# Layer-3 layernorm scales computed in batches of three chunks instead of four, with a short last batch and a new place for the scale step in the vector engine's loop

A Trainium2 kernel in raw Bass, reviewed for correctness before it was run.

## The reference

~~~python
import numpy as np
import jax
import jax.numpy as jnp
def _softmax(x, axis=-1):
    return jax.nn.softmax(x, axis=axis)
def _gelu(x):
    return jax.nn.gelu(x, approximate=True)
def _silu(x):
    return jax.nn.silu(x)
def _sigmoid(x):
    return jax.nn.sigmoid(x)
def _layernorm(x, axis=-1, eps=1e-5):
    m = jnp.mean(x, axis=axis, keepdims=True)
    v = jnp.var(x, axis=axis, keepdims=True)
    return (x - m) / jnp.sqrt(v + eps)
def _scatter_add(tgt, idx, src, axis=0):
    return tgt.at[idx].add(src)
def _segment_sum(src, seg, n):
    return jax.ops.segment_sum(src, seg, n)
kernel_name = 'mk_adj_preln_d4_adj_64_6379af'
def setup_inputs(seed: int = 0):
    np.random.seed(seed)
    _w = jnp.asarray
    def _rec_inputs():
        import jax
        import jax.numpy as jnp
        _gk = jax.random.key(seed)
        x = -0.006082 + 1.001 * jax.random.normal(jax.random.fold_in(_gk, 1), (128, 128, 64), jnp.float32)
        _a = jax.random.bernoulli(jax.random.fold_in(_gk, 2), 0.0625, (128, 128, 128))
        _a = jnp.logical_or(_a, jnp.swapaxes(_a, -1, -2))
        _a = jnp.logical_or(_a, jnp.eye(128, dtype=bool))
        _af = _a.astype(jnp.float32)
        _af = _af * jax.random.uniform(jax.random.fold_in(_gk, 3), (128, 128, 128), jnp.float32, 0.05, 4.42607)
        adj = _af
        _nm = jnp.ones((128, 128), dtype=bool)
        nodemask = jnp.where(_nm, 1.0, 0.0).astype(jnp.float32)
        return x, adj, nodemask
    x, adj, nodemask = _rec_inputs()
    def _L0_gnn_setup():
        import jax, jax.numpy as jnp
        import numpy as np
        key = jax.random.key(seed)
        ks = jax.random.split(key, 6)
        B, N, F, H, O = (2, 512, 64, 192, 64)
        x = jax.random.normal(ks[0], (B, N, F), dtype=jnp.float32)
        adj = jax.random.normal(ks[1], (B, N, N), dtype=jnp.float32)
        W1 = jax.random.normal(ks[2], (2 * F, H), dtype=jnp.float32) * (1.0 / np.sqrt(2 * F))
        b1 = jax.random.normal(ks[3], (H,), dtype=jnp.float32) * 0.02
        W2 = jax.random.normal(ks[4], (H, O), dtype=jnp.float32) * (1.0 / np.sqrt(H))
        b2 = jax.random.normal(ks[5], (O,), dtype=jnp.float32) * 0.02
        return {'x': x, 'adj': adj, 'W1': W1, 'b1': b1, 'W2': W2, 'b2': b2}
    _L0_gnn_all = _L0_gnn_setup()
    _L0_gnn_in = {k: v for k, v in _L0_gnn_all.items() if k in ('W1', 'b1', 'W2', 'b2', )}
    del _L0_gnn_all
    def _L1_gnn_setup():
        import jax, jax.numpy as jnp
        import numpy as np
        NORM = 1.0
        def _glorot(key, shape):
            fan_in, fan_out = shape
            lim = float(np.sqrt(6.0 / (fan_in + fan_out)))
            return jax.random.uniform(key, shape, jnp.float32, -lim, lim)
        def _gcn_layer(h, adj, W, b):
            msg = h @ W + b
            agg = jnp.einsum('bij,bjd->bid', adj, msg) / NORM
            return jax.nn.relu(agg)
        key = jax.random.key(seed)
        ks = jax.random.split(key, 12)
        B, N = (8, 2048)
        latent, hidden, out_dim = (64, 128, 64)
        inp = {'latent_features': jax.random.normal(ks[0], (B, N, latent), jnp.float32), 'adjacency_matrix': jax.random.uniform(ks[1], (B, N, N), jnp.float32), 'node_mask': jnp.ones((B, N, 1), jnp.float32), 'W0': _glorot(ks[2], (latent, hidden)), 'b0': jnp.zeros((hidden,), jnp.float32), 'W1': _glorot(ks[3], (hidden, hidden)), 'b1': jnp.zeros((hidden,), jnp.float32), 'W2': _glorot(ks[4], (hidden, hidden)), 'b2': jnp.zeros((hidden,), jnp.float32), 'Wout': _glorot(ks[5], (hidden, out_dim)), 'bout': jnp.zeros((out_dim,), jnp.float32)}
        return inp
    _L1_gnn_all = _L1_gnn_setup()
    _L1_gnn_in = {k: v for k, v in _L1_gnn_all.items() if k in ('W0', 'b0', 'W1', 'b1', 'W2', 'b2', 'Wout', 'bout', )}
    del _L1_gnn_all
    def _L2_gnn_setup():
        import jax, jax.numpy as jnp
        import numpy as np
        B, N, D_IN, D_OUT = (16, 2048, 64, 64)
        BN_EPS = 1e-05
        key = jax.random.key(seed)
        k_x, k_adj, k_len, k_w = jax.random.split(key, 4)
        x = jax.random.normal(k_x, (B, N, D_IN), dtype=jnp.float32)
        adj_matrix = jax.random.uniform(k_adj, (B, N, N), dtype=jnp.float32)
        lengths = jax.random.randint(k_len, (B,), N // 2, N + 1)
        mask = (jnp.arange(N)[None, :] < lengths[:, None]).astype(jnp.float32)
        weight = jax.random.normal(k_w, (D_IN, D_OUT), dtype=jnp.float32) * np.sqrt(2.0 / (D_IN + D_OUT))
        bias = jnp.zeros((D_OUT,), dtype=jnp.float32)
        gamma = jnp.ones((D_OUT,), dtype=jnp.float32)
        beta = jnp.zeros((D_OUT,), dtype=jnp.float32)
        return {'x': x, 'adj_matrix': adj_matrix, 'mask': mask, 'weight': weight, 'bias': bias, 'gamma': gamma, 'beta': beta}
    _L2_gnn_all = _L2_gnn_setup()
    _L2_gnn_in = {k: v for k, v in _L2_gnn_all.items() if k in ('weight', 'bias', 'gamma', 'beta', )}
    del _L2_gnn_all
    def _L3_gnn_setup():
        import jax, jax.numpy as jnp
        import numpy as np
        B, N, H = (4, 512, 64)
        key = jax.random.key(seed)
        ks = jax.random.split(key, 11)
        s = 0.05
        return {'t': jnp.float32(0.5), 'h': jax.random.normal(ks[0], (B, N, H), dtype=jnp.float32), 'adjacency': jax.random.uniform(ks[1], (B, N, N), dtype=jnp.float32), 'W1': jax.random.normal(ks[2], (2 * H, H), dtype=jnp.float32) * s, 'b1': jax.random.normal(ks[3], (H,), dtype=jnp.float32) * s, 'W2': jax.random.normal(ks[4], (H, H), dtype=jnp.float32) * s, 'b2': jax.random.normal(ks[5], (H,), dtype=jnp.float32) * s, 'E1': jax.random.normal(ks[6], (2 * H, H), dtype=jnp.float32) * s, 'be1': jax.random.normal(ks[7], (H,), dtype=jnp.float32) * s, 'E2': jax.random.normal(ks[8], (H, 1), dtype=jnp.float32) * s, 'be2': jax.random.normal(ks[9], (1,), dtype=jnp.float32) * s}
    _L3_gnn_all = _L3_gnn_setup()
    _L3_gnn_in = {k: v for k, v in _L3_gnn_all.items() if k in ('t', 'W1', 'b1', 'W2', 'b2', 'E1', 'be1', 'E2', 'be2', )}
    del _L3_gnn_all
    return {
        "x": x,
        "adj": adj,
        "nodemask": nodemask,
        "L0_gnn_W1": _L0_gnn_in["W1"],
        "L0_gnn_b1": _L0_gnn_in["b1"],
        "L0_gnn_W2": _L0_gnn_in["W2"],
        "L0_gnn_b2": _L0_gnn_in["b2"],
        "L1_gnn_W0": _L1_gnn_in["W0"],
        "L1_gnn_b0": _L1_gnn_in["b0"],
        "L1_gnn_W1": _L1_gnn_in["W1"],
        "L1_gnn_b1": _L1_gnn_in["b1"],
        "L1_gnn_W2": _L1_gnn_in["W2"],
        "L1_gnn_b2": _L1_gnn_in["b2"],
        "L1_gnn_Wout": _L1_gnn_in["Wout"],
        "L1_gnn_bout": _L1_gnn_in["bout"],
        "L2_gnn_weight": _L2_gnn_in["weight"],
        "L2_gnn_bias": _L2_gnn_in["bias"],
        "L2_gnn_gamma": _L2_gnn_in["gamma"],
        "L2_gnn_beta": _L2_gnn_in["beta"],
        "L3_gnn_t": _L3_gnn_in["t"],
        "L3_gnn_W1": _L3_gnn_in["W1"],
        "L3_gnn_b1": _L3_gnn_in["b1"],
        "L3_gnn_W2": _L3_gnn_in["W2"],
        "L3_gnn_b2": _L3_gnn_in["b2"],
        "L3_gnn_E1": _L3_gnn_in["E1"],
        "L3_gnn_be1": _L3_gnn_in["be1"],
        "L3_gnn_E2": _L3_gnn_in["E2"],
        "L3_gnn_be2": _L3_gnn_in["be2"],
    }
def reference(x, adj, nodemask, L0_gnn_W1, L0_gnn_b1, L0_gnn_W2, L0_gnn_b2, L1_gnn_W0, L1_gnn_b0, L1_gnn_W1, L1_gnn_b1, L1_gnn_W2, L1_gnn_b2, L1_gnn_Wout, L1_gnn_bout, L2_gnn_weight, L2_gnn_bias, L2_gnn_gamma, L2_gnn_beta, L3_gnn_t, L3_gnn_W1, L3_gnn_b1, L3_gnn_W2, L3_gnn_b2, L3_gnn_E1, L3_gnn_be1, L3_gnn_E2, L3_gnn_be2):
    import jax
    import jax.numpy as jnp
    def _L0_gnn_ref(x, adj, W1, b1, W2, b2):
        import jax, jax.numpy as jnp
        import numpy as np
        F = x.shape[-1]
        mask = (adj > 0.0).astype(x.dtype)
        W1a, W1b = (W1[:F], W1[F:])
        xj_proj = x @ W1a
        diff = x[:, :, None, :] - x[:, None, :, :]
        h = jax.nn.relu(xj_proj[:, :, None, :] + diff @ W1b + b1)
        hm = jnp.einsum('bjkh,bjk->bjh', h, mask)
        deg = jnp.sum(mask, axis=-1)
        return hm @ W2 + deg[..., None] * b2
    def _L1_gnn_ref(latent_features, adjacency_matrix, node_mask, W0, b0, W1, b1, W2, b2, Wout, bout):
        import jax, jax.numpy as jnp
        import numpy as np
        NORM = 1.0
        def _glorot(key, shape):
            fan_in, fan_out = shape
            lim = float(np.sqrt(6.0 / (fan_in + fan_out)))
            return jax.random.uniform(key, shape, jnp.float32, -lim, lim)
        def _gcn_layer(h, adj, W, b):
            msg = h @ W + b
            agg = jnp.einsum('bij,bjd->bid', adj, msg) / NORM
            return jax.nn.relu(agg)
        h = _gcn_layer(latent_features, adjacency_matrix, W0, b0)
        h = _gcn_layer(h, adjacency_matrix, W1, b1)
        h = _gcn_layer(h, adjacency_matrix, W2, b2)
        return (h @ Wout + bout) * node_mask
    def _L2_gnn_ref(x, adj_matrix, mask, weight, bias, gamma, beta):
        import jax, jax.numpy as jnp
        import numpy as np
        B, N, D_IN, D_OUT = (16, 2048, 64, 64)
        BN_EPS = 1e-05
        y = jnp.matmul(adj_matrix, x) + x
        y = jnp.matmul(y, weight) + bias
        norm = jnp.linalg.norm(y, axis=2, keepdims=True)
        y = y / jnp.maximum(norm, 1e-12)
        m = mask[..., None]
        cnt = jnp.sum(mask)
        mean = jnp.sum(y * m, axis=(0, 1)) / cnt
        var = jnp.sum((y - mean) ** 2 * m, axis=(0, 1)) / cnt
        y = ((y - mean) / jnp.sqrt(var + BN_EPS) * gamma + beta) * m
        return jax.nn.relu(y)
    def _L3_gnn_ref(t, h, adjacency, W1, b1, W2, b2, E1, be1, E2, be2):
        import jax, jax.numpy as jnp
        import numpy as np
        B, N, H = (4, 512, 64)
        messages = jnp.einsum('bij,bjh->bih', adjacency, h)
        node_in = jnp.concatenate([h, messages], axis=-1)
        dh = jnp.tanh(node_in @ W1 + b1) @ W2 + b2
        hd = h.shape[-1]
        pi = h @ E1[:hd]
        pj = h @ E1[hd:]
        eh = jnp.tanh(pi[:, :, None, :] + pj[:, None, :, :] + be1)
        edge_updates = (eh @ E2)[..., 0] + be2[0]
        _ = adjacency + edge_updates
        return dh
    h = jnp.maximum(_layernorm(x, axis=-1), 0.0)
    x = x + _L0_gnn_ref(h, adj, L0_gnn_W1, L0_gnn_b1, L0_gnn_W2, L0_gnn_b2)
    h = jnp.maximum(_layernorm(x, axis=-1), 0.0)
    x = x + _L1_gnn_ref(h, adj, nodemask[..., None], L1_gnn_W0, L1_gnn_b0, L1_gnn_W1, L1_gnn_b1, L1_gnn_W2, L1_gnn_b2, L1_gnn_Wout, L1_gnn_bout)
    h = jnp.maximum(_layernorm(x, axis=-1), 0.0)
    x = x + _L2_gnn_ref(h, adj, nodemask, L2_gnn_weight, L2_gnn_bias, L2_gnn_gamma, L2_gnn_beta)
    h = jnp.maximum(_layernorm(x, axis=-1), 0.0)
    x = x + _L3_gnn_ref(L3_gnn_t, h, adj, L3_gnn_W1, L3_gnn_b1, L3_gnn_W2, L3_gnn_b2, L3_gnn_E1, L3_gnn_be1, L3_gnn_E2, L3_gnn_be2)
    return x
_drawn_inputs = setup_inputs
def setup_inputs(seed=0):
    import zlib
    import numpy as np
    out = dict(_drawn_inputs(seed))
    spreads = {'L1_gnn_b0': (0.0, 0.1),
     'L1_gnn_b1': (0.0, 0.755),
     'L1_gnn_b2': (0.0, 0.8),
     'L1_gnn_bout': (0.0, 0.8),
     'L2_gnn_bias': (0.0, 0.8),
     'L2_gnn_gamma': (1.0, 0.6),
     'L2_gnn_beta': (0.0, 0.8)}
    factors = {'L0_gnn_b1': 3.298,
     'L2_gnn_weight': 8.0,
     'L3_gnn_W1': 8.0,
     'L3_gnn_b1': 8.0,
     'L3_gnn_W2': 8.0,
     'L3_gnn_b2': 8.0}
    for name, (base, spread) in spreads.items():
        noise = np.random.default_rng([zlib.crc32(name.encode()), seed]).standard_normal(out[name].shape)
        drawn = base * np.exp(spread * noise) if base else spread * noise
        out[name] = jnp.asarray(drawn.astype(out[name].dtype))
    for name, factor in factors.items():
        out[name] = (out[name] * factor).astype(out[name].dtype)
    return out
~~~

## The kernel before

This version passed the check below.

Parts that the change does not touch are left out, as marked.

~~~python
import concourse.bass as bass
from concourse import mybir
from contextlib import ExitStack
F32 = mybir.dt.float32
F16 = mybir.dt.float16
I32 = mybir.dt.int32
ALU = mybir.AluOpType
ACT = mybir.ActivationFunctionType
AX = mybir.AxisListType
def gnn_stack_kernel(nc, a, out):
    B, N, F = a["x"].shape
    H = a["L0_gnn_W2"].shape[0]
    D1 = a["L1_gnn_W0"].shape[1]
    GS = 4
    NG = B // GS
    NI = NG // 2
    SU = 4
    SC = 2 * SU
    SS = 3
    SB = 2
    SW = 256
    MAXR = -(-N // SC)
    MINC = 2
    NC = MAXR - MINC
    MAXC = MAXR
    WHOLE = 1.5 * 2.0 ** 23
    EPS = 1e-5
    KEY = 257.0
    XC = 512
    NXC = B * F // XC
    GX = XC // F
    ctx = ExitStack()
    with ctx:
        def sb(name, shape, dt=F32):
            return ctx.enter_context(nc.sbuf_tensor(name, shape, dt))
        def sem(name):
            return ctx.enter_context(nc.semaphore(name))
# ... lines 38 to 84 left out
        bn6 = sb("bn6", [N, B, 6])
        var = sb("var", [N, B])
        dif = sb("dif", [N, B])
        msum = sb("msum", [N, B])
        std = sb("std", [N, B])
        rstd = sb("rstd", [N, B])
        nmr = sb("nmr", [N, B])
# ... lines 92 to 94 left out
        CH = SC * N
# ... lines 96 to 99 left out
        def place(size):
            places[0] += size
            assert places[0] <= 2 * (B * F + 4 * XC)
            return work[:, places[0] - size:places[0]]
        onehot = place(2 * CH)
        onehot2 = place(SS * N)
# ... lines 106 to 139 left out
        SLOT = (1, 2, 4, 5)
# ... lines 141 to 146 left out
        slots = ctx.enter_context(nc.psum_tensor("slot_banks", [N, 4 * 512], F32))
        bank = [slots[:, n * 512:(n + 1) * 512] for n in range(4)]
        bank += [ctx.enter_context(nc.psum_tensor(f"bank{n}", [N, 512], F32)) for n in range(4, 8)]
# ... lines 150 to 172 left out
        def row(ap, n):
            return ap.rearrange("(a n) -> a n", a=1)
        def spread(ap, n):
            return ap.unsqueeze(0).broadcast_to([N, n])
        loads0 = [
            (w1a[:, :], a["L0_gnn_W1"][0:F, :]), (w1b[:, :], a["L0_gnn_W1"][F:2 * F, :]),
# ... lines 179 to 200 left out
        ALL_W = 16 * len(loads)
        def load_adj(eng, g, p):
            eng.dma_start(adj_in[:, p, :].rearrange("i (b j) -> i b j", j=N), adj_v[:, ds(GS * g, GS), :])\
               .then_inc(s_adj[p], 16)
        every = slice(0, B)
        halves = (slice(0, B // 2), slice(B // 2, B))
        most, last_ones = slice(0, 3 * B // 4), slice(3 * B // 4, B)
        def layernorm_std(act, n, cols=every):
            act.wait_ge(s_var64, n)
            nc.scalar.activation(std[:, cols], var[:, cols], ACT.Sqrt, bias=eps_col[:, 0:1], scale=1.0 / F)\
              .then_inc(s_std, 1)
        def layernorm_var(dve, n, cols=every):
# ... lines 213 to 215 left out
            v.tensor_tensor(dif[:, cols], m0, m1, ALU.subtract)
            v.tensor_tensor(var[:, cols], q0, q1, ALU.add).then_inc(s_lnstep, 1)
            dve.wait_ge(s_lnstep, 2 * n - 1)
            v.scalar_tensor_tensor(out=dif[:, cols], in0=dif[:, cols], scalar=F / 4.0, in1=dif[:, cols],
                                   op0=ALU.mult, op1=ALU.mult).then_inc(s_lnstep, 1)
            dve.wait_ge(s_lnstep, 2 * n)
            v.tensor_tensor(var[:, cols], var[:, cols], dif[:, cols], ALU.add).then_inc(s_var64, 1)
        def layernorm_rstd(dve, n, cols=every):
            v = nc.vector
            dve.wait_ge(s_std, n)
            v.reciprocal(rstd[:, cols], std[:, cols]).then_inc(s_rstd, 1)
            dve.wait_ge(s_rstd, n)
            v.scalar_tensor_tensor(out=nmr[:, cols], in0=msum[:, cols], scalar=-0.5, in1=rstd[:, cols],
# ... lines 229 to 232 left out
        def stats(b):
            return nc.vector.bn_stats(bn6[:, ds(b, 1), :].rearrange("p a t -> p (a t)"), x[:, ds(b * F, F)])
        s_adjTp = sem("adj_transposed")
        s_sg = sem("sign_made")
# ... lines 237 to 280 left out
        def unit(pair, first, count):
            return slots[:, pair * SU * SW:(pair + 1) * SU * SW].rearrange("p (t c) -> p t c", c=SW)[:, first:first + count, 0:H]
        def known(v):
            return isinstance(v, int)
        def pe_adj(pe, g, p, use):
            pe.wait_ge(s_adj[p], use * 16 + 16)
# ... lines 287 to 318 left out
        def pe_host_ranks(pe, g, p):
# ... lines 320 to 324 left out
            for q in range(GS):
                cols = slice(q * N, (q + 1) * N)
                nc.tensor.matmul(pA3[:, cols], rankT[:, cols], host[:, p, cols], start=False, stop=(q == GS - 1))
            for q in range(GS):
                cols = slice(q * N, (q + 1) * N)
                last = nc.tensor.matmul(pH[:, cols], host[:, p, cols], ident16[:, :], start=True, stop=True)
            last.then_inc(s_hr, 1)
# ... lines 332 to 360 left out
        def pe_seeds(pair, count, node, q):
            for t in range(0, count, SB):
                for e, part in enumerate((ac_hi, ac_lo)):
                    n = SB if e == 0 else min(SB, count - t)
                    nc.tensor.matmul(unit(pair, t, n), node, part[:, q, 0:H].unsqueeze(1).broadcast_to([N, n, H]),
                                     start=(e == 0), stop=False)
        def pe_gathers(pair, count, hot, q, seeded=True):
            for t in range(count):
                for e, part in enumerate((ac_hi, ac_lo)):
                    last = nc.tensor.matmul(unit(pair, t, 1), hot(t), part[:, q, H:2 * H].unsqueeze(1),
                                            start=False, stop=(e == 1 and (t % SB == SB - 1 or t == count - 1)),
                                            skip_group_check=not seeded)
            return last
        def pe_half(pe, k, q, at, cnt, seed):
            pair = (q + k) % 2
# ... lines 376 to 384 left out
        def pe_slots(pe, b, g, u, q, regs, first_done, halfway, between):
            cnt, prev, pos, later = regs
            def next_chunk():
                pe.reg_mov(prev, cnt)
                pe.reg_add(cnt, cnt, 1)
                pe.reg_alu(pos, pos, CH, ALU.bitwise_xor)
                return pe.snap(pos, min_val=0, max_val=CH)
            pe.wait_ge(s_lo, b + 1)
            pe.wait_ge(s_n, g + 1)
# ... lines 394 to 429 left out
        def group_of(b, g, u, q, back):
            r = q - back
            if 0 <= r < GS:
                return g, u, r
            return (g - 1, 1 - u, r + GS) if r < 0 else (g + 1, 1 - u, r - GS)
        def act_adj(act, g, p):
            act.wait_ge(s_adjTp, g + 1)
# ... lines 437 to 456 left out
        def act_rank_nodes(act, g):
            act.wait_ge(s_rkT, g + 1)
            act.wait_ge(s_first, g + 1)
            for q in range(GS):
                cols = slice(q * N, (q + 1) * N)
                last = nc.scalar.activation(rankT[:, cols], pA3[:, cols], ACT.Identity, bias=shift[:, q:q + 1])
            last.then_inc(s_rankT, 1)
# ... lines 464 to 587 left out
        def dve_half(k, q):
            sums = acc[:, q, :].rearrange("p (t h) -> p t h", t=SU)
            nc.vector.scalar_tensor_tensor(out=sums, in0=unit((q + k) % 2, 0, SU), scalar=0.0, in1=sums,
                                           op0=ALU.min, op1=ALU.add).then_inc(s_free[k], 1)
        def dve_slots(dve, b, g, u, q, regs, gap, halfway, middle, beside, summed, late):
            cnt, prev, pos, old, count_reg = regs
# ... lines 594 to 657 left out
        with nc.Block() as block:
# ... lines 659 to 730 left out
            def _(act):
                for dst, src in loads0:
                    act.dma_start(dst, src).then_inc(s_w0, 16)
                act.wait_ge(s_const, 1)
                nc.scalar.activation(std[:, 0:1], eps_col[:, 0:1], ACT.Sqrt)
                act_adj(act, 0, 0)
                act_rank(act, 0, 0, 0, SC)
# ... lines 738 to 951 left out
        ST = 7
# ... lines 953 to 961 left out
        def l1_bank(u, st):
            return bank[4 * u + (2 if st == ST - 1 else st % 2)]
        def norm_graph(s_done, u, b, q, last):
            ins = nc.scalar.activation(hn[:, u, SLOT[q] * F:(SLOT[q] + 1) * F], x[:, ds((b + q) * F, F)], ACT.Relu,
# ... lines 966 to 968 left out
        def grp(u, i):
            return 2 * i + u
        with nc.Block() as block:
            @block.tensor
            def _(pe):
# ... lines 974 to 978 left out
                with pe.Fori(0, NI) as i:
                    for st in range(ST):
                        for u in range(2):
# ... lines 982 to 989 left out
                            for q in range(GS if st != 1 else 0):
                                cols = slice(q * N, (q + 1) * N)
                                if st == 0:
                                    last = nc.tensor.matmul(ps[0:F + 1, cols], h1[:, u, q, :],
# ... lines 994 to 1040 left out
            def _(dve):
# ... lines 1042 to 1047 left out
                def pair_stats(i, first, count):
                    for e in range(first, first + count):
                        last = stats(2 * GS * i + e)
                    return last
                def group_pair(i, before):
                    for st in (2, 4):
# ... lines 1054 to 1072 left out
                          .then_inc(s_c1[u], 1)
                    for u in range(2):
                        dve.wait_ge(s_c1[u], ST * i + ST)
                        nc.vector.tensor_tensor(up3[u], up3[u],
                                                nm[:, ds(GS * grp(u, i), GS)].unsqueeze(2).broadcast_to([N, GS, F]),
                                                ALU.mult).then_inc(s_t1[u], 1)
                    for u in range(2):
                        xg = x[:, ds(GS * grp(u, i) * F, GS * F)]
                        dve.wait_ge(s_t1[u], 2 * i + 1)
                        nc.vector.tensor_tensor(xg, xg, upd[:, u, :], ALU.add).then_inc(s_t1[u], 1)
                group_pair(0, None)
                with dve.Fori(1, NI - 1) as i:
                    group_pair(i, i - 1)
                dve.wait_ge(s_bn1, 3 * NI // 4)
                layernorm_var(dve, 5, most)
                layernorm_rstd(dve, 5, most)
                group_pair(NI - 1, NI - 2)
                for u in range(2):
                    dve.wait_ge(s_t1[u], 2 * NI)
                pair_stats(NI - 1, 0, 2 * GS).then_inc(s_bn1, 1)
        s_hn2 = [sem(f"l2_h_normalised{u}") for u in range(2)]
        s_agg2 = [sem(f"l2_neighbours_summed{u}") for u in range(2)]
        s_aggs2 = [sem(f"l2_neighbour_sums_copied{u}") for u in range(2)]
        s_lin2 = [sem(f"l2_product_made{u}") for u in range(2)]
        s_y2 = [sem(f"l2_y_written{u}") for u in range(2)]
        s_sq = sem("l2_row_squares_step")
        def pairs(eng, pair):
            pair(0)
            with eng.Fori(1, NI - 1) as i:
                pair(i)
            pair(NI - 1)
        def following(i, u):
            if u == 0:
                return i, 1
            return None if known(i) and i == NI - 1 else (i + 1, 0)
        def preceding(i, u):
            if u == 1:
                return i, 0
            return None if known(i) and i == 0 else (i - 1, 1)
        with nc.Block() as block:
            @block.tensor
            def _(pe):
                def neighbours(i, u):
                    pe.wait_ge(s_hn2[u], i + 1)
                    for q in range(GS):
                        odd = q % 2
                        first = (SLOT[q] - 1 + odd) * F
                        last = nc.tensor.matmul(bank[4 * u][:, (q // 2) * N:(q // 2 + 1) * N],
                                                hn[:, u, first:first + 2 * F],
                                                adjT[:, ds((GS * grp(u, i) + q) * N, N)],
                                                start=(odd == 0), stop=(odd == 1))
                    last.then_inc(s_agg2[u], 1)
                def product(i, u):
                    pe.wait_ge(s_aggs2[u], i + 1)
                    if not (known(i) and i == 0):
                        pe.wait_ge(s_y2[u], i)
                    for t in range(GS // 2):
                        last = nc.tensor.matmul(bank[4 * u + 1][:, t * 2 * F:(t + 1) * 2 * F],
                                                msg[:, u, t * N:(t + 1) * N], l2w[:, :], start=True, stop=True)
                    last.then_inc(s_lin2[u], 1)
                def pair(i):
                    for u in range(2):
                        ahead = following(i, u)
                        if ahead is not None:
                            neighbours(*ahead)
                        product(i, u)
                neighbours(0, 0)
                pairs(pe, pair)
            @block.scalar
            def _(act):
                act.wait_ge(s_ln, 5)
                for u in range(2):
                    for q in range(GS):
                        norm_graph(s_hn2[u], u, GS * u, q, q == GS - 1)
                layernorm_std(act, 6, last_ones)
                act.wait_ge(s_ln, 6)
                with act.Fori(0, NI - 1) as i:
                    for u in range(2):
                        act.wait_ge(s_agg2[u], i + 1)
                        for q in range(GS):
                            norm_graph(s_hn2[u], u, GS * grp(u, i + 1), q, q == GS - 1)
            @block.vector
            def _(dve):
                v = nc.vector
                dve.wait_ge(s_bn1, NI)
                layernorm_var(dve, 6, last_ones)
                layernorm_rstd(dve, 6, last_ones)
                def copy_sums(i, u):
                    dve.wait_ge(s_agg2[u], i + 1)
                    v.tensor_copy(msg[:, u, 0:2 * N], bank[4 * u][:, 0:2 * N]).then_inc(s_aggs2[u], 1)
                def write_y(i, u):
                    b0 = GS * grp(u, i)
                    dve.wait_ge(s_lin2[u], i + 1)
                    v.tensor_tensor(y[:, ds(b0 * F, GS * F)].rearrange("p (q f) -> p q f", q=GS),
                                    bank[4 * u + 1][:, 0:GS * F].rearrange("p (q f) -> p q f", q=GS),
                                    l2b[:, :].unsqueeze(1).broadcast_to([N, GS, F]), ALU.add).then_inc(s_y2[u], 1)
                def stats_y(i, u):
                    b0 = GS * grp(u, i)
                    dve.wait_ge(s_y2[u], i + 1)
                    for q in range(GS):
                        last = v.bn_stats(bn6[:, ds(b0 + q, 1), :].rearrange("p a t -> p (a t)"),
                                          y[:, ds((b0 + q) * F, F)])
                    return last
                def pair(i):
                    for u in range(2):
                        ahead = following(i, u)
                        if ahead is not None:
                            copy_sums(*ahead)
                        before = preceding(i, u)
                        if before is not None:
                            stats_y(*before)
                        write_y(i, u)
                copy_sums(0, 0)
                pairs(dve, pair)
                stats_y(NI - 1, 1).then_inc(s_sq, 1)
                m0, q0, m1, q1 = (bn6[:, :, k] for k in (1, 2, 4, 5))
                dve.wait_ge(s_sq, 1)
                v.tensor_tensor(dif[:, :], m0, m0, ALU.mult)
                v.tensor_tensor(msum[:, :], m1, m1, ALU.mult)
                v.tensor_tensor(var[:, :], q0, q1, ALU.add).then_inc(s_sq, 1)
                dve.wait_ge(s_sq, 2)
                v.tensor_tensor(dif[:, :], dif[:, :], msum[:, :], ALU.add).then_inc(s_sq, 1)
                dve.wait_ge(s_sq, 3)
                v.scalar_tensor_tensor(out=ss[:, :], in0=dif[:, :], scalar=F / 2.0, in1=var[:, :],
                                       op0=ALU.mult, op1=ALU.add).then_inc(s_sq, 1)
        s_nrm = sem("row_norms_ready")
        s_y = [sem(f"y_chunk_normalised{k}") for k in range(2)]
        s_cutmask = sem("block_mask_step")
        s_ms = sem("y_masked_sums_made")
        s_blk = sem("own_blocks_cut")
        s_tot = sem("blocks_added_up")
        s_vb = sem("batchnorm_step")
        s_mean = sem("batchnorm_mean_ready")
        s_d = [sem(f"y_chunk_centred{k}") for k in range(2)]
        s_dq = sem("y_chunk_squared")
        s_dms = sem("y_square_chunk_summed")
        s_var = sem("batchnorm_std_ready")
        s_ya = sem("y_chunk_scaled")
        s_yb = sem("y_chunk_shifted")
        s_yc = sem("y_chunk_masked_relu")
        s_xn = sem("x_updated_layer2")
        s_bn2 = sem("layer3_stats_made")
        s_hn3 = [sem(f"l3_h_normalised{u}") for u in range(2)]
        s_agg3 = [sem(f"l3_neighbours_summed{u}") for u in range(2)]
        s_aggs3 = [sem(f"l3_neighbour_sums_copied{u}") for u in range(2)]
        s_lin3 = [sem(f"l3_hidden_made{u}") for u in range(2)]
        s_tanh = [sem(f"l3_tanh_made{u}") for u in range(2)]
        s_dh = [sem(f"l3_product_made{u}") for u in range(2)]
        s_xb = [sem(f"l3_x_with_bias_made{u}") for u in range(2)]
        s_new = [sem(f"l3_x_updated{u}") for u in range(2)]
        s_out = [sem(f"stored{u}") for u in range(2)]
        s_lnq = sem("l3_scales_step")
        s_ln3 = sem("l3_scales_ready")
        s_minus = sem("minus_half_set")
        s_root = sem("inverse_root_estimated")
        minus_half = sb("minus_half", [N, 4 * GX])
        LEAD = 6
        QC = 4
        QG = QC * GX
        blk, block_mask = tmp[0:GX, 0, :], tmp[0:GX, 1, :]
        def yc(c):
            return y[:, ds(c * XC, XC)]
        def xc(c):
            return x[:, ds(c * XC, XC)]
        def g3(ap):
            return ap.rearrange("p (g f) -> p g f", f=F)
        def per_graph(t, c):
            return t[:, ds(c * GX, GX)].unsqueeze(2).broadcast_to([N, GX, F])
        def per_feature(t):
            return t.unsqueeze(1).broadcast_to([N, GX, F])
        def scale_and_shift(dve, c):
            v = nc.vector
            v.tensor_tensor(g3(yc(c)), g3(yc(c)), per_feature(stat[:, 5, :]), ALU.mult).then_inc(s_ya, 1)
            dve.wait_ge(s_ya, c + 1)
            v.tensor_tensor(g3(yc(c)), g3(yc(c)), per_feature(beta[:, :]), ALU.add).then_inc(s_yb, 1)
        def add_to_x(dve, c):
            v = nc.vector
            dve.wait_ge(s_yc, 2 * c + 2)
            v.tensor_tensor(xc(c), xc(c), yc(c), ALU.add).then_inc(s_xn, 1)
            dve.wait_ge(s_xn, c + 1)
            for e in range(GX):
                last = stats(c * GX + e)
            last.then_inc(s_bn2, 1)
            if c % QC == QC - 1:
                variances(dve, c // QC)
        def variances(dve, k):
            v = nc.vector
            cols = slice(k * QG, (k + 1) * QG)
            m0, q0, m1, q1 = (bn6[:, cols, t] for t in (1, 2, 4, 5))
            dve.wait_ge(s_bn2, QC * k + QC)
            v.tensor_tensor(msum[:, cols], m0, m1, ALU.add)
            v.tensor_tensor(var[:, cols], q0, q1, ALU.add)
            v.tensor_tensor(dif[:, cols], m0, m1, ALU.subtract).then_inc(s_lnq, 1)
            dve.wait_ge(s_lnq, 6 * k + 1)
            v.tensor_scalar(var[:, cols], var[:, cols], 1.0 / F, EPS, ALU.mult, ALU.add)
            v.scalar_tensor_tensor(out=dif[:, cols], in0=dif[:, cols], scalar=0.25, in1=dif[:, cols],
                                   op0=ALU.mult, op1=ALU.mult).then_inc(s_lnq, 1)
            dve.wait_ge(s_lnq, 6 * k + 2)
            v.tensor_tensor(var[:, cols], var[:, cols], dif[:, cols], ALU.add).then_inc(s_lnq, 1)
        def scales(dve, k):
            v = nc.vector
            cols = slice(k * QG, (k + 1) * QG)
            root, error = std[:, cols], dif[:, cols]
            dve.wait_ge(s_root, k + 1)
            v.scalar_tensor_tensor(out=error, in0=root, scalar=-0.5, in1=root, op0=ALU.mult, op1=ALU.mult)             .then_inc(s_lnq, 1)
            dve.wait_ge(s_lnq, 6 * k + 4)
            v.tensor_tensor(error, error, var[:, cols], ALU.mult).then_inc(s_lnq, 1)
            dve.wait_ge(s_lnq, 6 * k + 5)
            v.scalar_tensor_tensor(out=rstd[:, cols], in0=error, scalar=1.5, in1=root, op0=ALU.add, op1=ALU.mult)             .then_inc(s_lnq, 1)
            dve.wait_ge(s_lnq, 6 * k + 6)
            v.scalar_tensor_tensor(out=nmr[:, cols], in0=msum[:, cols], scalar=-0.5, in1=rstd[:, cols],
                                   op0=ALU.mult, op1=ALU.mult).then_inc(s_ln3, 1)
        def inverse_roots(pool):
            g = nc.gpsimd
            g.memset(minus_half[:, :], -0.5).then_inc(s_minus, 1)
            pool.wait_ge(s_minus, 1)
            for k in range(NXC // QC):
                cols = slice(k * QG, (k + 1) * QG)
                pool.wait_ge(s_lnq, 6 * k + 3)
                g.tensor_tensor(std[:, cols], var[:, cols], minus_half[:, :], ALU.pow).then_inc(s_root, 1)
        def fold_in(dve):
            v = nc.vector
            def copy_sums(i, u):
                dve.wait_ge(s_agg3[u], i + 1)
                v.tensor_copy(msg[:, u, :], bank[4 * u][:, :]).then_inc(s_aggs3[u], 1)
            def update(i, u):
                if i > 0:
                    dve.wait_ge(s_out[u], 16 * i)
                v.tensor_tensor(upd[:, u, :].rearrange("p (q f) -> p q f", q=GS),
                                x[:, ds(GS * grp(u, i) * F, GS * F)].rearrange("p (q f) -> p q f", q=GS),
                                l3b2[:, :].unsqueeze(1).broadcast_to([N, GS, F]), ALU.add).then_inc(s_xb[u], 1)
                dve.wait_ge(s_dh[u], i + 1)
                dve.wait_ge(s_xb[u], i + 1)
                v.tensor_tensor(upd[:, u, :], bank[4 * u + 2][:, 0:GS * F], upd[:, u, :], ALU.add)\
                 .then_inc(s_new[u], 1)
            for c in range(3):
                scale_and_shift(dve, c)
            for c in range(LEAD - 1):
                add_to_x(dve, c)
                if c + 3 <= LEAD:
                    scale_and_shift(dve, c + 3)
                if c == QC - 1:
                    scales(dve, 0)
            copy_sums(0, 0)
            for i in range(NI):
                copy_sums(i, 1)
                if i > 0:
                    update(i - 1, 1)
                if i + LEAD - 1 < NXC:
                    add_to_x(dve, i + LEAD - 1)
                if i + 1 < NI:
                    copy_sums(i + 1, 0)
                update(i, 0)
                if i + LEAD - 1 < NXC and (i + LEAD - 1) % QC == QC - 1:
                    scales(dve, (i + LEAD - 1) // QC)
                if i + LEAD + 1 < NXC:
                    scale_and_shift(dve, i + LEAD + 1)
            update(NI - 1, 1)
        def fold_in_act(act):
            def masked_relu(c, half):
                act.wait_ge(s_yb, c + 1)
                for b in range(c * GX + half * GX // 2, c * GX + (half + 1) * GX // 2):
                    yb = y[:, b * F:(b + 1) * F]
                    last = act.activation(yb, yb, ACT.Relu, scale=nm[:, b:b + 1])
                last.then_inc(s_yc, 1)
            def norm_group(i, u):
                if u == 0 and i % QC == 0:
                    act.wait_ge(s_ln3, i // QC + 1)
                for q in range(GS):
                    norm_graph(s_hn3[u], u, GS * grp(u, i), q, q == GS - 1)
            nc.scalar.activation(cnt_col[:, 0:1], eps_col[:, 0:1], ACT.Tanh)
            for c in range(LEAD - 1):
                masked_relu(c, 0)
                masked_relu(c, 1)
            norm_group(0, 0)
            norm_group(0, 1)
            masked_relu(LEAD - 1, 0)
            masked_relu(LEAD - 1, 1)
            for i in range(NI):
                for u in range(2):
                    if i + 1 < NI:
                        act.wait_ge(s_agg3[u], i + 1)
                        norm_group(i + 1, u)
                    act.wait_ge(s_lin3[u], i + 1)
                    nc.scalar.activation(hid[:, u, 0:2 * N], bank[4 * u + 1][:, 0:2 * N], ACT.Tanh,
                                         bias=l3b1[:, 0:1]).then_inc(s_tanh[u], 1)
                    if i + LEAD < NXC:
                        masked_relu(i + LEAD, u)
        def normalise(eng, ops, k):
            with eng.Fori(0, NXC // 2) as n:
                c = 2 * n + k
                ops.tensor_tensor(g3(yc(c)), g3(yc(c)), per_graph(ss, c), ALU.mult).then_inc(s_y[k], 1)
        def centre(eng, ops, k):
            with eng.Fori(0, NXC // 2) as n:
                c = 2 * n + k
                ops.tensor_tensor(g3(yc(c)), g3(yc(c)), per_feature(stat[:, 1, :]), ALU.subtract).then_inc(s_d[k], 1)
        with nc.Block() as block:
            @block.tensor
            def _(pe):
                for c in range(NXC):
                    pe.wait_ge(s_y[c % 2], c // 2 + 1)
                    last = nc.tensor.matmul(bank[0][0:GX, :], nm[:, c * GX:(c + 1) * GX], y[:, c * XC:(c + 1) * XC],
                                            start=(c == 0), stop=(c == NXC - 1))
                last.then_inc(s_ms, 1)
                pe.wait_ge(s_blk, 1)
                nc.tensor.matmul(bank[1][:, :], ones[0:GX, :], blk, start=True, stop=True).then_inc(s_tot, 1)
                for c in range(NXC):
                    pe.wait_ge(s_dq, c + 1)
                    nc.tensor.matmul(bank[2][0:GX, :], nm[:, c * GX:(c + 1) * GX], tmp[:, 2 + c % 2, :],
                                     start=(c == 0), stop=(c == NXC - 1)).then_inc(s_dms, 1)
                pe.wait_ge(s_blk, 2)
                nc.tensor.matmul(bank[3][:, :], ones[0:GX, :], blk, start=True, stop=True).then_inc(s_tot, 1)
                def neighbours(i, u):
                    pe.wait_ge(s_hn3[u], i + 1)
                    ps = bank[4 * u]
                    for q in range(GS):
                        odd = q % 2
                        first = (SLOT[q] - 1 + odd) * F
                        nc.tensor.matmul(ps[:, (q // 2) * N:(q // 2 + 1) * N], hn[:, u, first:first + 2 * F],
                                         adjT[:, ds((GS * grp(u, i) + q) * N, N)], start=(odd == 0), stop=(odd == 1))
                    for t in range(GS // 2):
                        first = SLOT[2 * t] * F
                        last = nc.tensor.transpose(ps[:, (2 + t) * N:(3 + t) * N], hn[:, u, first:first + 2 * F],
                                                   ident[:, :])
                    last.then_inc(s_agg3[u], 1)
                def hidden(i, u):
                    pe.wait_ge(s_aggs3[u], i + 1)
                    nc.tensor.matmul(bank[4 * u + 1][:, 0:2 * N], l3wb[:, :], msg[:, u, 0:2 * N], start=True, stop=False)
                    nc.tensor.matmul(bank[4 * u + 1][:, 0:2 * N], l3wa[:, :], msg[:, u, 2 * N:4 * N],
                                     start=False, stop=True).then_inc(s_lin3[u], 1)
                def product(i, u):
                    pe.wait_ge(s_tanh[u], i + 1)
                    if not (known(i) and i == 0):
                        pe.wait_ge(s_new[u], i)
                    for t in range(GS // 2):
                        last = nc.tensor.matmul(bank[4 * u + 2][:, t * 2 * F:(t + 1) * 2 * F],
                                                hid[:, u, t * N:(t + 1) * N], l3w2[:, :], start=True, stop=True)
                    last.then_inc(s_dh[u], 1)
                def pair(i):
                    for u in range(2):
                        ahead, behind = following(i, u), preceding(i, u)
                        if ahead is not None:
                            neighbours(*ahead)
                        hidden(i, u)
                        if behind is not None:
                            product(*behind)
                neighbours(0, 0)
                pairs(pe, pair)
                product(NI - 1, 1)
            @block.vector
            def _(dve):
                v = nc.vector
                steps = [0]
                def settled(ins):
                    steps[0] += 1
                    ins.then_inc(s_vb, 1)
                    dve.wait_ge(s_vb, steps[0])
                dve.wait_ge(s_nrm, 1)
                settled(v.tensor_scalar(ss[:, :], ss[:, :], 1e-12, None, ALU.max))
                settled(v.reciprocal(ss[:, :], ss[:, :]))
                normalise(dve, v, 0)
                dve.wait_ge(s_ms, 1)
                dve.wait_ge(s_cutmask, 3)
                v.tensor_tensor(blk, bank[0][0:GX, :], block_mask, ALU.mult).then_inc(s_blk, 1)
                dve.wait_ge(s_tot, 1)
                settled(v.tensor_reduce(stat[:, 0, :], bank[1][:, :].rearrange("p (g f) -> p f g", f=F), AX.X, ALU.add))
                v.tensor_scalar(stat[:, 1, :], stat[:, 0, :], rcnt[:, :], None, ALU.mult).then_inc(s_mean, 1)
                dve.wait_ge(s_mean, 1)
                centre(dve, v, 0)
                dve.wait_ge(s_dms, NXC)
                v.tensor_tensor(blk, bank[2][0:GX, :], block_mask, ALU.mult).then_inc(s_blk, 1)
                dve.wait_ge(s_tot, 2)
                settled(v.tensor_reduce(stat[:, 2, :], bank[3][:, :].rearrange("p (g f) -> p f g", f=F), AX.X, ALU.add))
                settled(v.tensor_scalar(stat[:, 3, :], stat[:, 2, :], rcnt[:, :], None, ALU.mult))
                dve.wait_ge(s_var, 1)
                settled(v.reciprocal(stat[:, 5, :], stat[:, 4, :]))
                settled(v.tensor_tensor(stat[:, 5, :], stat[:, 5, :], gamma[:, :], ALU.mult))
                fold_in(dve)
            @block.scalar
            def _(act):
                act.activation(ss[:, :], ss[:, :], ACT.Sqrt).then_inc(s_nrm, 1)
                for c in range(NXC):
                    act.wait_ge(s_d[c % 2], c // 2 + 1)
                    if c >= 2:
                        act.wait_ge(s_dms, c - 1)
                    act.activation(tmp[:, 2 + c % 2, :], yc(c), ACT.Square).then_inc(s_dq, 1)
                act.wait_ge(s_vb, 5)
                act.activation(stat[:, 4, :], stat[:, 3, :], ACT.Sqrt, bias=eps_col[:, 0:1]).then_inc(s_var, 1)
                fold_in_act(act)
            @block.gpsimd
            def _(pool):
                g = nc.gpsimd
                g.memset(block_mask, 1.0).then_inc(s_cutmask, 1)
                pool.wait_ge(s_cutmask, 1)
                g.affine_select(out=block_mask, in_=block_mask, compare_op=ALU.is_ge, fill=0.0,
                                base=0, pattern=[[1, XC]], channel_multiplier=-F).then_inc(s_cutmask, 1)
                pool.wait_ge(s_cutmask, 2)
                g.affine_select(out=block_mask, in_=block_mask, compare_op=ALU.is_ge, fill=0.0,
                                base=F - 1, pattern=[[-1, XC]], channel_multiplier=F).then_inc(s_cutmask, 1)
                pool.wait_ge(s_vb, 2)
                normalise(pool, g, 1)
                pool.wait_ge(s_mean, 1)
                centre(pool, g, 1)
                inverse_roots(pool)
            @block.sync
            def _(sp):
                with sp.Fori(0, NI) as i:
                    for u in range(2):
                        sp.wait_ge(s_new[u], i + 1)
                        sp.dma_start(out_v[:, ds(GS * grp(u, i), GS), :],
# ... lines 1483 to 1485 left out
_INS = ["x", "adj", "nodemask", "L0_gnn_W1", "L0_gnn_b1", "L0_gnn_W2", "L0_gnn_b2",
# ... lines 1487 to 1489 left out
_OUTS = [((128, 128, 64), "float32")]
def kernel(**inputs):
# ... lines 1492 to 1497 left out
    for name in _INS:
        v = _np.ascontiguousarray(inputs[name])
        arrays[f"in_{name}_dram"] = v
        args[name] = nc.dram_tensor(f"in_{name}_dram", v.shape, _mybir.dt.from_np(v.dtype), kind="ExternalInput").ap()
    outs = [nc.dram_tensor(f"out_{i}_dram", s, _mybir.dt.from_np(_np.dtype(d)), kind="ExternalOutput").ap()
            for i, (s, d) in enumerate(_OUTS)]
    gnn_stack_kernel(nc, args, outs[0])
    r = _run(nc, [arrays], core_ids=[0])
    return r.results[0]["out_0_dram"]
~~~

## The change

The layer-3 layernorm statistics are gathered chunk by chunk, and the inverse root is taken per batch with help from GpSimd. The change shrinks a batch from four chunks to three so that the first scales are ready sooner. Sixteen chunks now make six batches, the last holding a single chunk. The scale step also moves ahead of the next group's copy and update, so that the ScalarE normalisation waits less.

~~~diff
--- before.py
+++ after.py
@@ -1224,12 +1224,12 @@
         s_lnq = sem("l3_scales_step")
         s_ln3 = sem("l3_scales_ready")
         s_minus = sem("minus_half_set")
         s_root = sem("inverse_root_estimated")
-        minus_half = sb("minus_half", [N, 4 * GX])
         LEAD = 6
-        QC = 4
-        QG = QC * GX
+        QC = 3
+        NB = (NXC + QC - 1) // QC
+        minus_half = sb("minus_half", [N, QC * GX])
         blk, block_mask = tmp[0:GX, 0, :], tmp[0:GX, 1, :]
         def yc(c):
             return y[:, ds(c * XC, XC)]
         def xc(c):
@@ -1252,15 +1252,17 @@
             dve.wait_ge(s_xn, c + 1)
             for e in range(GX):
                 last = stats(c * GX + e)
             last.then_inc(s_bn2, 1)
-            if c % QC == QC - 1:
+            if c % QC == QC - 1 or c == NXC - 1:
                 variances(dve, c // QC)
+        def batch(k):
+            return slice(k * QC * GX, min((k + 1) * QC, NXC) * GX)
         def variances(dve, k):
             v = nc.vector
-            cols = slice(k * QG, (k + 1) * QG)
+            cols = batch(k)
             m0, q0, m1, q1 = (bn6[:, cols, t] for t in (1, 2, 4, 5))
-            dve.wait_ge(s_bn2, QC * k + QC)
+            dve.wait_ge(s_bn2, min(QC * k + QC, NXC))
             v.tensor_tensor(msum[:, cols], m0, m1, ALU.add)
             v.tensor_tensor(var[:, cols], q0, q1, ALU.add)
             v.tensor_tensor(dif[:, cols], m0, m1, ALU.subtract).then_inc(s_lnq, 1)
             dve.wait_ge(s_lnq, 6 * k + 1)
@@ -1270,9 +1272,9 @@
             dve.wait_ge(s_lnq, 6 * k + 2)
             v.tensor_tensor(var[:, cols], var[:, cols], dif[:, cols], ALU.add).then_inc(s_lnq, 1)
         def scales(dve, k):
             v = nc.vector
-            cols = slice(k * QG, (k + 1) * QG)
+            cols = batch(k)
             root, error = std[:, cols], dif[:, cols]
             dve.wait_ge(s_root, k + 1)
             v.scalar_tensor_tensor(out=error, in0=root, scalar=-0.5, in1=root, op0=ALU.mult, op1=ALU.mult)             .then_inc(s_lnq, 1)
             dve.wait_ge(s_lnq, 6 * k + 4)
@@ -1285,12 +1287,13 @@
         def inverse_roots(pool):
             g = nc.gpsimd
             g.memset(minus_half[:, :], -0.5).then_inc(s_minus, 1)
             pool.wait_ge(s_minus, 1)
-            for k in range(NXC // QC):
-                cols = slice(k * QG, (k + 1) * QG)
+            for k in range(NB):
+                cols = batch(k)
                 pool.wait_ge(s_lnq, 6 * k + 3)
-                g.tensor_tensor(std[:, cols], var[:, cols], minus_half[:, :], ALU.pow).then_inc(s_root, 1)
+                g.tensor_tensor(std[:, cols], var[:, cols], minus_half[:, 0:cols.stop - cols.start], ALU.pow)\
+                 .then_inc(s_root, 1)
         def fold_in(dve):
             v = nc.vector
             def copy_sums(i, u):
                 dve.wait_ge(s_agg3[u], i + 1)
@@ -1310,22 +1313,21 @@
             for c in range(LEAD - 1):
                 add_to_x(dve, c)
                 if c + 3 <= LEAD:
                     scale_and_shift(dve, c + 3)
-                if c == QC - 1:
-                    scales(dve, 0)
+            scales(dve, 0)
             copy_sums(0, 0)
             for i in range(NI):
                 copy_sums(i, 1)
                 if i > 0:
                     update(i - 1, 1)
                 if i + LEAD - 1 < NXC:
                     add_to_x(dve, i + LEAD - 1)
+                if (i + 2) % QC == 0 and (i + 2) // QC < NB:
+                    scales(dve, (i + 2) // QC)
                 if i + 1 < NI:
                     copy_sums(i + 1, 0)
                 update(i, 0)
-                if i + LEAD - 1 < NXC and (i + LEAD - 1) % QC == QC - 1:
-                    scales(dve, (i + LEAD - 1) // QC)
                 if i + LEAD + 1 < NXC:
                     scale_and_shift(dve, i + LEAD + 1)
             update(NI - 1, 1)
         def fold_in_act(act):
~~~

## The check

The check is the build for the chip, then a run in the instruction-level simulator with its race detector on. The run must end, and the outputs must be finite and agree with the reference within bounds. The ways it can end:

A. it passes
B. a data race: two accesses to the same memory (SBUF, PSUM or DRAM) that nothing orders, a PSUM bank conflict among them
C. a semaphore race: a wait that different increments can meet, or an increment or clear that is not ordered with a wait and can change what the wait sees
D. deadlock or hang: instructions wait on each other for ever, whether the build finds the cycle, the simulator stops, or the run times out
E. NaN or inf turns up in an output or on the way
F. wrong values: finite, but they differ from the reference by more than the check allows
G. a read of memory that was never written or still holds another tile's data, or an access out of bounds
H. the build refuses the kernel: no space, an operand or instruction that the hardware rules do not allow, or a check of the builder such as low-precision accumulation
I. the chip stops the program with an error

## The review, before the run

Sizes: `NXC` = 16, `GX` = 8, `NI` = 16, `LEAD` = 6, `QC` = 3, `NB` = 6. `batch(k)` gives columns 0–24, 24–48, 48–72, 72–96, 96–120 and 120–128. These are disjoint and cover all 128 graphs.

**Shapes.** `minus_half` is now [128, 24] and is read as `minus_half[:, 0:cols.stop - cols.start]`, which is 24 or 8 wide. It matches `std` and `var` in both cases. Safe.

**ScalarE side.** `norm_group` waits `s_ln3 >= i // QC + 1` at i = 0, 3, 6, 9, 12, 15, so for 1 to 6. Pair i uses graphs 8i to 8i+7, which is chunk i, and batch i//3 covers it. `scales` runs for k = 0, then for k = 1 to 5 at i = 1, 4, 7, 10, 13, so there are six increments. The counts agree.

**GpSimd side.** `inverse_roots` waits `s_lnq >= 6 * k + 3` and raises `s_root` once per batch. `scales(k)` waits `s_root >= k + 1`. This orders `var` before the pow and `std` before its reader. It assumes that `s_lnq` advances as variances(k), scales(k), variances(k+1).

**`s_bn2`.** The wait is `min(QC * k + QC, NXC)`, which gives 3, 6, 9, 12, 15, 16. One increment comes per chunk, so each wait is met when `variances` is called.

**`s_lnq`, the place to trust least.** `variances(k)` adds 3 and `scales(k)` adds 3. The waits are absolute: `6 * k + 1` and `6 * k + 2` in `variances`, `6 * k + 4` to `6 * k + 6` in `scales`. Every increment comes from VectorE, which executes its waits in program order. So `scales(k)` must be issued before `variances(k + 1)`.

The order on VectorE is:
- Lead loop: variances(0) at c = 2, then scales(0). `s_lnq` = 6.
- i = 0: add_to_x(5) calls variances(1), giving 9. i = 1: scales(1), giving 12.
- i = 3: variances(2), giving 15. i = 4: scales(2), giving 18.
- i = 6: variances(3), giving 21. i = 7: scales(3), giving 24.
- i = 9: add_to_x(14) calls variances(4), giving 27.
- i = 10: add_to_x(15) comes first. Its test `c % QC == QC - 1 or c == NXC - 1` is true through the second half, so it calls variances(5). Only after that comes `if (i + 2) % QC == 0`, which would issue scales(4).

In variances(5) the subtract raises `s_lnq` from 27 to 28. The next instruction is `dve.wait_ge(s_lnq, 6 * k + 1)` with k = 5, which asks for 31. The missing three increments belong to scales(4), which stands behind this wait on the same engine. No other engine increments `s_lnq`, so VectorE stops for ever.

The others then run dry. GpSimd has passed its wait for 27, done batch 4, and waits for 33. ScalarE cannot get past `s_ln3 >= 5` at pair 12. TensorE waits for `s_hn3` or `s_aggs3`, and SP waits for `s_new`.

The short last batch causes this. Its chunk follows chunk 14 by one trip, while the regular batches leave three trips between two `variances` calls. The old `QC` of 4 divided 16, so scales(k) always fell between them.

**Earlier failure?** Up to i = 10 the dependences on `s_yc`, `s_agg3`, `s_dh` and `s_out` are those of the passing version. Moving `scales` ahead of `copy_sums(i + 1, 0)` adds only a wait on GpSimd, which needs nothing from later VectorE work. Column slices of different batches do not overlap, so reads and writes of `var`, `dif`, `std`, `msum`, `rstd` and `nmr` do not collide. PSUM banks and matmul flags are untouched. The arithmetic per column is unchanged.

Chances: A 2%, B 1%, C 1%, D 94%, E 0.5%, F 0.5%, G 0.5%, H 0.4%, I 0.1%.

Forecast: D.

## The result

The version deadlocked.

~~~text
DeadlockException: Deadlock detected!
simulate(): machine quiescent with 35 timeline(s) still parked — deadlock:
  core 0 I-10306: parked on DeviceAcquire { device: Engine { engine: PE, component: WAIT_STAGE }, role: OTHER, parts: DeviceParts { mask: 65535, mode: 0 } }
  core 0 I-10306: parked on SemWait { wait: SyncWait { sync_type: semaphore, id: 212, ant_name: Some("l3_neighbour_sums_copied0"), wait_mode: sem_ge_reg, wait_value: None, wait_reg: Some("PE_tmp_10260") }, receive_overhead_ns: 29 }
  core 0 I-10307: parked on DeviceAcquire { device: Engine { engine: PE, component: WAIT_STAGE }, role: OTHER, parts: DeviceParts { mask: 65535, mode: 0 } }
  core 0 I-10310: parked on DeviceAcquire { device: Engine { engine: PE, component: WAIT_STAGE }, role: OTHER, parts: DeviceParts { mask: 65535, mode: 0 } }
  core 0 I-10904: parked on SemWait { wait: SyncWait { sync_type: semaphore, id: 226, ant_name: Some("l3_scales_step"), wait_mode: sem_ge_imm, wait_value: Some(31), wait_reg: None }, receive_overhead_ns: 7 }
  core 0 I-10905: parked on DeviceAcquire { device: Engine { engine: DVE, component: WAIT_STAGE }, role: OTHER, parts: DeviceParts { mask: 65535, mode: 0 } }
  core 0 I-10907: parked on DeviceAcquire { device: Engine { engine: DVE, component: WAIT_STAGE }, role: OTHER, parts: DeviceParts { mask: 65535, mode: 0 } }
  core 0 I-10909: parked on DeviceAcquire { device: Engine { engine: DVE, component: WAIT_STAGE }, role: OTHER, parts: DeviceParts { mask: 65535, mode: 0 } }
  core 0 I-10911: parked on DeviceAcquire { device: Engine { engine: DVE, component: WAIT_STAGE }, role: OTHER, parts: DeviceParts { mask: 65535, mode: 0 } }
  core 0 I-10913: parked on DeviceAcquire { device: Engine { engine: DVE, component: WAIT_STAGE }, role: OTHER, parts: DeviceParts { mask: 65535, mode: 0 } }
  core 0 I-10915: parked on DeviceAcquire { device: Engine { engine: DVE, component: WAIT_STAGE }, role: OTHER, parts: DeviceParts { mask: 65535, mode: 0 } }
  core 0 I-10917: parked on DeviceAcquire { device: Engine { engine: DVE, component: WAIT_STAGE }, role: OTHER, parts: DeviceParts { mask: 65535, mode: 0 } }
  core 0 I-10919: parked on DeviceAcquire { device: Engine { engine: DVE, component: WAIT_STAGE }, role: OTHER, parts: DeviceParts { mask: 65535, mode: 0 } }
  core 0 I-11384: parked on SemWait { wait: SyncWait { sync_type: semaphore, id: 227, ant_name: Some("l3_scales_ready"), wait_mode: sem_ge_imm, wait_value: Some(5), wait_reg: None }, receive_overhead_ns: 8 }
[cut]
~~~

## The repair

A later version passed the same check. Against the failing version:

~~~diff
--- before.py
+++ after.py
@@ -1247,20 +1247,18 @@
             v.tensor_tensor(g3(yc(c)), g3(yc(c)), per_feature(beta[:, :]), ALU.add).then_inc(s_yb, 1)
         def add_to_x(dve, c):
             v = nc.vector
             dve.wait_ge(s_yc, 2 * c + 2)
             v.tensor_tensor(xc(c), xc(c), yc(c), ALU.add).then_inc(s_xn, 1)
             dve.wait_ge(s_xn, c + 1)
             for e in range(GX):
                 last = stats(c * GX + e)
             last.then_inc(s_bn2, 1)
-            if c % QC == QC - 1 or c == NXC - 1:
-                variances(dve, c // QC)
         def batch(k):
             return slice(k * QC * GX, min((k + 1) * QC, NXC) * GX)
         def variances(dve, k):
             v = nc.vector
             cols = batch(k)
             m0, q0, m1, q1 = (bn6[:, cols, t] for t in (1, 2, 4, 5))
             dve.wait_ge(s_bn2, min(QC * k + QC, NXC))
             v.tensor_tensor(msum[:, cols], m0, m1, ALU.add)
             v.tensor_tensor(var[:, cols], q0, q1, ALU.add)
@@ -1306,30 +1304,35 @@
                                 l3b2[:, :].unsqueeze(1).broadcast_to([N, GS, F]), ALU.add).then_inc(s_xb[u], 1)
                 dve.wait_ge(s_dh[u], i + 1)
                 dve.wait_ge(s_xb[u], i + 1)
                 v.tensor_tensor(upd[:, u, :], bank[4 * u + 2][:, 0:GS * F], upd[:, u, :], ALU.add)\
                  .then_inc(s_new[u], 1)
             for c in range(3):
                 scale_and_shift(dve, c)
             for c in range(LEAD - 1):
                 add_to_x(dve, c)
+                if c == QC - 1:
+                    variances(dve, 0)
                 if c + 3 <= LEAD:
                     scale_and_shift(dve, c + 3)
             scales(dve, 0)
             copy_sums(0, 0)
             for i in range(NI):
                 copy_sums(i, 1)
                 if i > 0:
                     update(i - 1, 1)
                 if i + LEAD - 1 < NXC:
                     add_to_x(dve, i + LEAD - 1)
                 if (i + 2) % QC == 0 and (i + 2) // QC < NB:
                     scales(dve, (i + 2) // QC)
+                last = i + LEAD - 1
+                if last == NXC - 1 or (last < NXC and last % QC == QC - 1):
+                    variances(dve, last // QC)
                 if i + 1 < NI:
                     copy_sums(i + 1, 0)
                 update(i, 0)
                 if i + LEAD + 1 < NXC:
                     scale_and_shift(dve, i + LEAD + 1)
             update(NI - 1, 1)
         def fold_in_act(act):
             def masked_relu(c, half):
                 act.wait_ge(s_yb, c + 1)
~~~

## Which parts matter

Each of these was run through the same check:

- only the part of the repair at lines 1256 to 1257 (from `if c % QC == QC - 1 or c == NXC - 1:`) of the failing version: deadlocked, as before
- only the part of the repair at lines 1315 to 1315 (from `if c + 3 <= LEAD:`) of the failing version: failed with a data race ("RaceCondition: Single-core race (core 0) / WRITE(var) without proper synchronization with prior op WRITE(var) which is DVE instruction #2675, but this WRITE is only synchronized with DVE instructions through #2674. / Prior Instruction I-10512 : DVE TensorTensor wait:S[l3_scales_step]>=2 out=[dt.float32@var_set:[[128, 128], [1, 24]]] in=[dt.float32@var_set:[[128, 128], [1, 24]], dt.float32@dif_set:[[128, 128], [1, 24]]] op=AluOpType.add  update:S[l3_scales_step]++1")
- only the part of the repair at lines 1327 to 1327 (from `if i + 1 < NI:`) of the failing version: failed with a data race ("RaceCondition: Single-core race (core 0) / WRITE(var) without proper synchronization with prior op WRITE(var) which is DVE instruction #2718, but this WRITE is only synchronized with DVE instructions through #2717. / Prior Instruction I-10572 : DVE TensorTensor wait:S[l3_scales_step]>=8 out=[dt.float32@var_set+24:[[128, 128], [1, 24]]] in=[dt.float32@var_set+24:[[128, 128], [1, 24]], dt.float32@dif_set+24:[[128, 128], [1, 24]]] op=AluOpType.add  update:S[l3_scales_step]++1")
- the repair without its part at lines 1256 to 1257 (from `if c % QC == QC - 1 or c == NXC - 1:`) of the failing version: failed with a data race ("RaceCondition: Single-core race (core 0) / WRITE(var) without proper synchronization with prior op WRITE(var) which is DVE instruction #2675, but this WRITE is only synchronized with DVE instructions through #2674. / Prior Instruction I-10512 : DVE TensorTensor wait:S[l3_scales_step]>=2 out=[dt.float32@var_set:[[128, 128], [1, 24]]] in=[dt.float32@var_set:[[128, 128], [1, 24]], dt.float32@dif_set:[[128, 128], [1, 24]]] op=AluOpType.add  update:S[l3_scales_step]++1")
- the repair without its part at lines 1315 to 1315 (from `if c + 3 <= LEAD:`) of the failing version: deadlocked, as before
- the repair without its part at lines 1327 to 1327 (from `if i + 1 < NI:`) of the failing version: deadlocked, as before

## Why

**The fault.** `s_lnq` has absolute targets. `variances(k)` raises it three times and waits for `6 * k + 1` and `6 * k + 2`. `scales(k)` raises it three times and waits for `6 * k + 4` to `6 * k + 6`. All these increments sit on VectorE, so `scales(k)` must be issued before `variances(k + 1)`.

Two edits together break this. The last batch holds only chunk 15, and `if c % QC == QC - 1 or c == NXC - 1:` calls `variances` for it one trip after chunk 14 closed batch 4. The scale step `if (i + 2) % QC == 0 and (i + 2) // QC < NB:` now runs, for batches 1 to 4, one trip after the batch's variances, and after `add_to_x` in that trip.

At i = 9, `add_to_x(14)` runs `variances(4)` and `s_lnq` stands at 27. At i = 10 the VectorE code order is:

1. `add_to_x(15)`, which calls `variances(5)`. Its subtract brings `s_lnq` to 28, and then it waits for 6·5 + 1 = 31.
2. `scales(4)`, which would add the missing three.

The waiter stands first and the holder stands behind it on the same engine. So `variances(5)` waits for `scales(4)`, which can never be reached.

The message agrees. I-10904 is parked on `l3_scales_step` at 31. I-11384 is parked on `l3_scales_ready` at 5, which is `i // QC + 1` for pair 12. `scales(4)` would have given that fifth increment. TensorE is parked on `l3_neighbour_sums_copied0`. VectorE stopped before `copy_sums(11, 0)`, so by the code this is `hidden(11, 0)`. The message prints no value for that wait.

**The repair.** It takes the `variances` call out of `add_to_x` (lines 1256 to 1257). It calls `variances(dve, 0)` in the lead loop, and it calls the other batches after the scale step in the main loop. At i = 10 `scales(4)` now brings the count to 30. `variances(5)` then raises it to 31 and passes. This cures the cycle, since the order that the counts need is now the order in the code. The waits themselves are unchanged.

The runs show that all three parts are needed:

- Without the lead-loop call, or without the main-loop call, it deadlocks. By the code some batches then never get `variances`, so GpSimd's wait on `6 * k + 3` is never met. The removal alone deadlocks the same way. By the code those are new stalls, not the one at 31; their messages are not printed.
- With the removal left out, or with either added call alone, some batch runs `variances` twice. The second call's first write of `var` stands ahead of its `s_lnq` waits, and no wait before it asks for the first call's third increment, so nothing orders it after the first call's last one, and the detector reports a race on `var`. The prior write has a wait of 2 and columns 0 to 23, or a wait of 8 and columns from 24. Those are batches 0 and 1.

So the lead-loop part has no share in the original cycle. It only replaces the batch 0 call that the removal takes away. Nothing in the repair is unrelated.

**Not settled.** Moving the scale step ahead of `add_to_x` should also restore the order. So should leaving it in the trip of its own batch's `variances`. Both were not run.

## On a chip

It would also hang a chip. VectorE would sit at a wait whose only remaining increments come later in its own stream, and the Trainium skill's "TensorE: Matmul & The Clock Gate" calls that engine's queue strict FIFO. "Debugging Trainium Hangs" in the same skill lists unsatisfiable semaphore waits as a cause of hangs; no chip run is shown.

## The review in hindsight

The forecast and its mechanism were right. The deciding step was listing VectorE's calls in issue order with the running value of `s_lnq`, down to "asks for 31. The missing three increments belong to scales(4), which stands behind this wait on the same engine." The tool then printed exactly 31 on that semaphore. The review's prediction of `s_ln3 >= 5` at pair 12 matches the printed wait on `l3_scales_ready`.

One flaw is real. "The short last batch causes this" gives only half the cause, and "The old `QC` of 4 divided 16, so scales(k) always fell between them" is not the full reason for the old safety. In the old main loop `scales` ran in the same trip as its own `variances`. By the code, a batch of three with that placement would put `scales(4)` in trip 9, before `variances(5)` in trip 10 (not run). The one-trip delay and its place after `add_to_x` are the other half.

## What to carry to other kernels

When several steps on one in-order engine share a semaphore with absolute targets, write out the issue order with the running count, and do the last, short batch by hand. A delay that is safe for full batches can be too long when the final batch closes one trip later. When a call is moved, remove the old one in the same edit: a second call can write before any wait asks for the first call's last increment, and the runs here reported that as a race.
